# A change to a kernel

A Trainium2 kernel in raw Bass. Each change is traced through the code before it is run; then its result is given, and at the end why.

## The inputs

From the reference program:

~~~python
kernel_name = 'mk_xattn_seq_d4_seqx_r4_80d237'
~~~

The reference program's inputs, by name, type and shape:

~~~text
x: float32 [4, 512, 512]
ctx_2048: float32 [4, 512, 512]
mask_Bx1xSxS2_ff0: float32 [4, 1, 512, 512]
mask_1x1xSxS2_fc1: float32 [1, 1, 512, 512]
mask_Bx1xSxS2_ff1: float32 [4, 1, 512, 512]
L0_xattn_Wq: float32 [512, 512]
L0_xattn_bq: float32 [512]
L0_xattn_Wk: float32 [512, 128]
L0_xattn_bk: float32 [128]
L0_xattn_Wv: float32 [512, 128]
L0_xattn_bv: float32 [128]
L0_xattn_Wo: float32 [512, 512]
L0_xattn_bo: float32 [512]
L0_xattn_gamma: float32 [512]
L0_xattn_beta: float32 [512]
L1_xattn_ln1_s: float32 [512]
L1_xattn_ln1_b: float32 [512]
L1_xattn_w_qkv: float32 [512, 1536]
L1_xattn_b_qkv: float32 [1536]
L1_xattn_w_ao: float32 [512, 512]
L1_xattn_b_ao: float32 [512]
L1_xattn_ln2_s: float32 [512]
L1_xattn_ln2_b: float32 [512]
L1_xattn_w_q: float32 [512, 512]
L1_xattn_b_q: float32 [512]
L1_xattn_w_kv: float32 [512, 1024]
L1_xattn_b_kv: float32 [1024]
L1_xattn_w_co: float32 [512, 512]
L1_xattn_b_co: float32 [512]
L1_xattn_ln3_s: float32 [512]
L1_xattn_ln3_b: float32 [512]
L1_xattn_w1: float32 [512, 2048]
L1_xattn_b1: float32 [2048]
L1_xattn_w2: float32 [2048, 512]
L1_xattn_b2: float32 [512]
L2_xattn_ln1_w: float32 [512]
L2_xattn_ln1_b: float32 [512]
L2_xattn_ln2_w: float32 [512]
L2_xattn_ln2_b: float32 [512]
L2_xattn_maa_x: float32 [512]
L2_xattn_maa_w1: float32 [512, 160]
L2_xattn_maa_w2: float32 [5, 32, 512]
L2_xattn_maa_stack: float32 [1, 5, 512]
L2_xattn_time_decay: float32 [512]
L2_xattn_td_w1: float32 [512, 64]
L2_xattn_td_w2: float32 [64, 512]
L2_xattn_u: float32 [32, 16, 1]
L2_xattn_Wr: float32 [512, 512]
L2_xattn_Wk: float32 [512, 512]
L2_xattn_Wv: float32 [512, 512]
L2_xattn_Wg: float32 [512, 512]
L2_xattn_Wo: float32 [512, 512]
L2_xattn_gn_w: float32 [512]
L2_xattn_gn_b: float32 [512]
L2_xattn_ffn_maa_k: float32 [512]
L2_xattn_ffn_maa_r: float32 [512]
L2_xattn_Wfk: float32 [512, 512]
L2_xattn_Wfr: float32 [512, 512]
L2_xattn_Wfv: float32 [512, 512]
L3_xattn_ln1_w: float32 [512]
L3_xattn_ln1_b: float32 [512]
L3_xattn_ln2_w: float32 [512]
L3_xattn_ln2_b: float32 [512]
L3_xattn_maa_x: float32 [512]
L3_xattn_maa_w1: float32 [512, 160]
L3_xattn_maa_w2: float32 [5, 32, 512]
L3_xattn_maa_stack: float32 [5, 512]
L3_xattn_time_decay: float32 [512]
L3_xattn_decay_w1: float32 [512, 64]
L3_xattn_decay_w2: float32 [64, 512]
L3_xattn_faaaa: float32 [32, 16]
L3_xattn_Wr: float32 [512, 512]
L3_xattn_Wk: float32 [512, 512]
L3_xattn_Wv: float32 [512, 512]
L3_xattn_Wg: float32 [512, 512]
L3_xattn_Wo: float32 [512, 512]
L3_xattn_gn_w: float32 [512]
L3_xattn_gn_b: float32 [512]
L3_xattn_ffn_maa_k: float32 [512]
L3_xattn_ffn_maa_r: float32 [512]
L3_xattn_ffn_Wk: float32 [512, 512]
L3_xattn_ffn_Wr: float32 [512, 512]
L3_xattn_ffn_Wv: float32 [512, 512]
~~~

## The kernel

This version passes the check below. Parts that the changes do not touch are left out, as marked.

~~~python
from contextlib import ExitStack
import concourse.bass as bass
from concourse import mybir
F32 = mybir.dt.float32
F32R = mybir.dt.float32r
ALU = mybir.AluOpType
ACT = mybir.ActivationFunctionType
AX = mybir.AxisListType
P = 128
B, L, H = 4, 512, 512
C = H // P
FFN = 4
WSLOTS = 3
RING = 3
RING0 = 4
# ... lines 16 to 29 left out
for _layer in (2, 3):
    BLOCKS += [f'{n}_{_layer}' for n in ('small', 'k', 'r', 'v', 'g', 'o', 'fk', 'fr', 'fv')]
# ... lines 32 to 39 left out
    def reach(self, *label):
        self.count += 1
        assert label not in self.marks, label
        self.marks[label] = self.count
        return self.sem, 1
    def when(self, *label):
        return self.sem, (self.known[label] if self.known is not None else 1)
class Ring:
    def __init__(self, known):
        self.labels, self.known = [], known
    def take(self, *label):
        self.labels.append(label)
        n = len(self.labels) - 1
        return RING0 + n % RING, self.labels[n - RING] if n >= RING else None
    def bank(self, *label):
        return RING0 + (self.known[label] if self.known is not None else 0) % RING
SIGNALS = ['tile_ready', 'scores_ready', 'context_ready', 'mlp_ready', 'fresh_ready',
           'act_emptied', 'dve_emptied', 'exp_done', 'act_done', 'scores_taken', 'dve_done', 'inverse_done',
           'pool_done', 'normalised']
LOADS = ['x_in', 'xT_in', 'ctx_in', 'rows_in', 'mask0_in', 'mask1_in', 'mask2_in', 's0_in', 'mixers_in', 'stack0', 'stack1', 'x_stored']
def build(nc, a, known, samples=B):
# ... lines 61 to 110 left out
    xa, at = place('xa', [P, C, L + 1], at)
# ... lines 112 to 117 left out
    act_hi, at = place('act_hi', [P, 3, C, L], at, F32R)
    act_lo, _ = place('act_lo', [P, 4, C, L], low_z - 16 * C * L, F32R)
# ... lines 120 to 151 left out
    gT, at = place('gT', [P, C, L], at)
# ... lines 153 to 163 left out
    recT, _ = place('recT', [P, C, L], low_z - 16 * C * L)
    with ExitStack() as stack:
        ps = stack.enter_context(nc.psum_tensor('ps', [P, 8, 512], F32))
# ... lines 167 to 169 left out
        ring = Ring((known or {}).get('ring'))
        S = sig
        tile_ready, act_emptied, dve_emptied = S['tile_ready'], S['act_emptied'], S['dve_emptied']
        act_done, dve_done, pool_done = S['act_done'], S['dve_done'], S['pool_done']
# ... lines 174 to 184 left out
        with nc.Block() as block:
# ... lines 186 to 189 left out
            def _(dve):
                for k, (n, s) in enumerate((('bq0', 0.25), ('bq1', 32.0 ** -0.5), ('bq2', 32.0 ** -0.5))):
                    dve.tensor_scalar(scaled[:, k * C:(k + 1) * C], cols[:, COL[n]:COL[n] + C], s, None, ALU.mult)
        def evac_wait(pe, label):
            if label in (act_emptied.known or {}):
                pe.wait_ge(*act_emptied.when(*label))
            else:
                pe.wait_ge(*dve_emptied.when(*label))
        def take(pe, *label):
            bank, before = ring.take(*label)
            if before is not None:
                evac_wait(pe, before)
            return ps[:, bank, :]
# ... lines 203 to 220 left out
        for l in (2, 3):
            LAST |= {f'small_{l}': ('decay', l, 3), f'k_{l}': ('kp', l, 3),
                     f'r_{l}': ('rp', l, 3), f'v_{l}': ('vp', l, 3), f'g_{l}': ('gp', l, 2), f'o_{l}': ('wo', l, 3),
                     f'fk_{l}': ('fk', l, 3), f'fr_{l}': ('fr', l, 3), f'fv_{l}': ('fv', l, 3)}
        MLP_ORDER = [n for n in BLOCKS if n.startswith(('up', 'down'))]
        SPLIT = {n: (mlp_w, k) for k, n in enumerate(MLP_ORDER)}
        for l in (2, 3):
            SPLIT |= {f'{n}_{l}': (ffn_w, k) for k, n in enumerate(('o', 'fk', 'fr', 'fv'))}
# ... lines 229 to 239 left out
        def act_w(act, name, *first):
            buf, k = SPLIT[name]
            w_wait(act, name)
            if k >= 2:
                order = MLP_ORDER if buf is mlp_w else [f'{n}_{name[-1]}' for n in ('o', 'fk', 'fr', 'fv')]
                act.wait_ge(*used(order[k - 2]))
            for w in first:
                act.wait_ge(*w)
            nc.scalar.activation(w_parts(name)[0], weights(name), ACT.Copy).then_inc(*act_done.reach('whi', name))
# ... lines 249 to 255 left out
        def dve_w(dve, name):
            dve.wait_ge(*act_done.when('whi', name))
            high, low = w_parts(name)
            nc.vector.tensor_tensor(low, weights(name), high.bitcast(F32), ALU.subtract).then_inc(*dve_done.reach('wlo', name))
# ... lines 260 to 269 left out
        def to_N3(pe, tile, name, src, tc, fin=None, ready=None, begins=True, ends=True):
            for fc in range(C):
                if ready is not None:
                    ready(fc)
                for k, (w, x_) in enumerate(three(w_parts(name), src)):
                    m = nc.tensor.matmul(tile, x_[:, fc, tc * P:(tc + 1) * P], w[:, fc * H:(fc + 1) * H],
                                         start=(begins and fc == 0 and k == 0), stop=(ends and fc == C - 1 and k == 2))
            if fin is not None:
                m.then_inc(*fin)
            return m
# ... lines 280 to 287 left out
        def to_N(pe, tile, w, src, tc, n=H, base_=0, fin=None, ready=None):
            for fc in range(C):
                if ready is not None:
                    ready(fc)
                m = nc.tensor.matmul(tile[:, 0:n], src[:, fc, tc * P:(tc + 1) * P],
                                     w[:, fc * H + base_:fc * H + base_ + n], start=(fc == 0), stop=(fc == C - 1))
            m.then_inc(*fin)
        def dve_stats(dve, tag, tc):
            nc.vector.bn_stats(stats[:, tc, :], x[:, tc, :]).then_inc(*dve_done.reach('stats', tag, tc))
            dve.wait_ge(*dve_done.when('stats', tag, tc))
            nc.vector.bn_aggr(moments[:, tc, :], stats[:, tc, :]).then_inc(*dve_done.reach('moments', tag, tc))
        def dve_normalise(dve, tag, tc, out):
            dve.wait_ge(*pool_done.when('rstd', tag, tc))
            nc.vector.tensor_scalar(out[:, tc, :], x[:, tc, :], moments[:, tc, 0:1], rstd[:, tc:tc + 1],
                                    ALU.subtract, ALU.mult).then_inc(*dve_done.reach('xn', tag, tc))
        def dve_norm(dve, tag, out, before, after=None):
            for tc in range(C + 1):
                if tc < C:
                    before(tc)
                    dve_stats(dve, tag, tc)
                if tc > 0:
                    dve_normalise(dve, tag, tc - 1, out)
                    if after is not None:
                        after(tc - 1)
        def pool_norm(pool, tag, eps, tiles=range(C)):
            for tc in tiles:
                pool.wait_ge(*dve_done.when('moments', tag, tc))
                nc.gpsimd.tensor_scalar(varep[:, tc:tc + 1], moments[:, tc, 1:2], 1.0, eps, ALU.mult, ALU.add)\
                    .then_inc(*pool_done.reach('varep', tag, tc))
                pool.wait_ge(*pool_done.when('varep', tag, tc))
                nc.gpsimd.tensor_tensor(rstd[:, tc:tc + 1], varep[:, tc:tc + 1], minus_half[:, 0:1], ALU.pow)\
                    .then_inc(*pool_done.reach('rstd', tag, tc))
        def pe_turn(pe, tag, src, what, wait, matrix=None):
            for c in range(C):
                tile = take(pe, what, tag, c)
                for t in range(C):
                    wait(pe, c, t)
                    m = nc.tensor.transpose(tile[:, t * P:(t + 1) * P], src[:, t, c * P:(c + 1) * P],
                                            (ident if matrix is None else matrix)[:, :])
                m.then_inc(*tile_ready.reach(what, tag, c))
        def pe_norm_turn(pe, tag, src):
            def wait(pe, c, t):
# ... lines 330 to 337 stand in the diff
                if parts:
                    act.wait_ge(*act_emptied.when('lnT', tag, c))
                    nc.scalar.activation(hi[:, c, :], out[:, c, :], ACT.Copy).then_inc(*act_done.reach('srcT_hi', c))
        class Attention:
            def __init__(self, tag, hd, groups, vcols, vblk, voff, qblk, kblk, koff, src, oblk, bq, bk, scale, mask, rowbv, rowbo):
                self.tag, self.hd, self.groups, self.vcols = tag, hd, groups, vcols
                self.vblk, self.voff, self.qblk, self.kblk, self.koff = vblk, voff, qblk, kblk, koff
                self.src, self.oblk, self.bq, self.bk, self.scale, self.mask = src, oblk, bq, bk, scale, mask
                self.kt = 3 * hd
                self.rowbv, self.rowbo = rowbv, rowbo
                self.shared = groups == 8
                self.heads = 4 * groups
                self.owner = 'adad' if self.shared else 'aaaa'
            def qi(self, g):
                return g if self.shared else g % 2
            def ki(self, g):
                return 2 + g % 2
            def parts(self, kind, g):
                if kind == 'k' and self.shared:
                    return khi0[:, :], klo0[:, :]
                idx = self.qi(g) if kind == 'q' else self.ki(g)
                return hi[:, idx, :], lo[:, idx, :]
        cross_src = ctxT
        A0 = Attention(0, 16, 8, 128, 'kv0', 128, 'q0', 'kv0', 0, cross_src, 'o0', 0, 'bk0', 0.25, maskA, 0, 1)
        A1 = Attention(1, 32, 4, 512, 'v1', 0, 'q1', 'k1', 0, srcT, 'o1', 1, 'bk1', 32.0 ** -0.5, maskB, 0, 1)
        A2 = Attention(2, 32, 4, 512, 'v2', 0, 'q2', 'k2', 0, cross_src, 'o2', 2, 'bk2', 32.0 ** -0.5, maskA, 2, 3)
        def pe_q(pe, A, g, fcs=range(C), tile=None, ready=None):
            tile = take(pe, 'q', A.tag, g) if tile is None else tile
            to_T(pe, tile, weights(A.qblk), srcT, g, fcs=fcs, ready=ready, fin=tile_ready.reach('q', A.tag, g) if C - 1 in fcs else None)
            return tile
        def pe_k(pe, A, g, fcs=range(C), tile=None, ready=None):
            label = ('k', A.tag) if A.shared else ('k', A.tag, g)
            tile = take(pe, *label) if tile is None else tile
            to_T(pe, tile, weights(A.kblk), A.src, 0 if A.shared else g, base_=A.koff, fcs=fcs, ready=ready,
                 fin=tile_ready.reach(*label) if C - 1 in fcs else None)
            return tile
        def pe_values(pe, A, tiles=range(C)):
            w_wait(pe, A.vblk)
            for tc in tiles:
                to_N(pe, take(pe, 'v', A.tag, tc), weights(A.vblk), A.src, tc, n=A.vcols, base_=A.voff,
                     fin=tile_ready.reach('v', A.tag, tc))
        def pe_queries(pe, A, chunks=None):
# ... lines 380 to 382 left out
            for g in (range(4 if A.shared else 2) if chunks is None else chunks):
                pe_q(pe, A, g, ready=(lambda fc: pe.wait_ge(*act_emptied.when('lnT', f'ln{A.tag}', fc))) if A.tag > 0 and g == 0 else None)
        def pe_attention(pe, A):
# ... lines 386 to 404 left out
            for n in range(A.heads + LAG + 1):
# ... lines 406 to 412 left out
                for half in range(2):
                    pair = (2 * half, 2 * half + 1)
                    if n < A.heads and not (A.shared and half == 1):
                        for qc in (range(C) if A.shared else pair):
# ... lines 417 to 421 left out
                            nc.tensor.matmul(ps[:, qc, :], qstack[0:A.kt, g % 2, i, qc * P:(qc + 1) * P],
                                             kstack[0:A.kt, g % 2, 0 if A.shared else i, :], start=True, stop=True)\
# ... lines 424 to 439 left out
                    if 0 <= m < A.heads:
                        for kc in pair:
                            tile = take(pe, 'pT', t, m, kc)
# ... lines 443 to 451 left out
            for tc in range(C):
                to_N(pe, take(pe, 'out', t, tc), weights(A.oblk), oT, tc, fin=tile_ready.reach('out', t, tc),
# ... lines 454 to 487 left out
        def act_split(act, A, kind, g):
# ... lines 489 to 497 left out
            nc.scalar.activation(split[:, s, :], ps[:, ring.bank(*label), :], ACT.Identity, bias=bias,
                                 scale=A.scale if kind == 'q' else 1.0).then_inc(*act_emptied.reach(*label))
            if not A.shared and g >= 2:
                act.wait_ge(sems[f'stack{g % 2}'], stack_total(A, g - 2))
            act.wait_ge(*act_emptied.when(*label))
            nc.scalar.activation(A.parts(kind, g)[0], split[:, s, :], ACT.Copy).then_inc(*act_done.reach(f'{kind}hi', t, g))
        last_split = {}
        def pool_split(pool, A, kind, g):
            t, s = A.tag, 0 if kind == 'q' else 1
            high, low = A.parts(kind, g)
# ... lines 508 to 510 left out
        def act_attention(act, A):
# ... lines 512 to 521 left out
            def empty(m, kc):
# ... lines 523 to 527 left out
                nc.scalar.activation(pT[:, m % 4, kc, :], ps[:, ring.bank('pT', t, m, kc), :], ACT.Copy)\
                    .then_inc(*act_emptied.reach('pT', t, m, kc))
# ... lines 530 to 552 left out
        def dve_values(dve, A, tiles):
# ... lines 554 to 556 left out
            for tc in tiles:
                dve.wait_ge(*tile_ready.when('v', t, tc))
                tile = ps[:, ring.bank('v', t, tc), :]
# ... lines 560 to 571 left out
        def dve_attention(dve, A):
# ... lines 573 to 598 left out
            def times_mask(n, half):
                two = slice(2 * half, 2 * half + 2)
                dve.wait_ge(*S['scores_ready'].when(t, n, 2 * half + 1))
                nc.vector.tensor_tensor(ps[:, two, :], ps[:, two, :], A.mask[:, two, :], ALU.mult)\
                    .then_inc(*S['scores_taken'].reach(t, n, half))
            def empty(m, kc):
# ... lines 605 to 607 left out
                nc.vector.tensor_copy(pT[:, m % 4, kc, :], ps[:, ring.bank('pT', t, m, kc), :])\
# ... lines 609 to 627 left out
        def residual(dve, t, tc):
            dve.wait_ge(*pool_done.when('biased', t, tc))
            dve.wait_ge(*tile_ready.when('out', t, tc))
            nc.vector.tensor_tensor(x[:, tc, :], ps[:, ring.bank('out', t, tc), :], x[:, tc, :], ALU.add)\
# ... lines 632 to 638 left out
        def pool_attention(pool, A):
# ... lines 640 to 646 left out
            for n in range(1, A.heads + 1):
# ... lines 648 to 653 left out
                for qc in range(C):
                    pool.wait_ge(*S['inverse_done'].when(t, n - 1, qc // 2))
                    p = probs[:, (n - 1) % PSLOTS, qc, :]
                    nc.gpsimd.tensor_scalar(p, p, row_inv[:, (n - 1) % PSLOTS, qc:qc + 1], 1.0, ALU.mult, ALU.mult)\
                        .then_inc(*S['normalised'].reach(t, n - 1, qc))
        def pool_neg(pool, A):
# ... lines 660 to 663 left out
            for qc in range(C):
                ins = nc.gpsimd.tensor_scalar(neg[:, qc, :], A.mask[:, qc, :], -1.0, 10000.0, ALU.add, ALU.mult)
# ... lines 666 to 668 left out
        HI_AT = {'xk2': 0, 'xr2': 1, 'gated': 2, 'kk': 2}
        def mix_wait(eng, l, name, c):
            eng.wait_ge(*(dve_done if c == C - 1 and name != 'g' else pool_done).when('mix', l, name, c))
        def pe_rwkv(pe, l):
# ... lines 673 to 675 left out
            FIRST = {'k': 3, 'r': OBANK, 'v': 2}
# ... lines 677 to 683 left out
            def decay_in(fc, mixed):
                src = mix[:, MIX_AT['w'], fc, :] if mixed else xa[:, fc, 1:L + 1]
# ... lines 686 to 691 left out
            def mixing(name, c):
                f = MIX_ROW[name]
                if c == 0:
                    pe.wait_ge(*dve_done.when('z_lo', l, name))
                    pe.wait_ge(*(act_emptied.when('z', l, int(f == 4)) if name in 'vg' else act_done.when('z_hi2', l, name)))
                tile = take(pe, 'mix', l, name, c)
                nc.tensor.matmul(tile, MIX_W[l][0:96, f * H + c * P:f * H + (c + 1) * P], zstack[0:96, f, :],
                                 start=True, stop=True).then_inc(*tile_ready.reach('mix', l, name, c))
            def project(hg, name, fcs=range(C)):
                if hg == 0 and 0 in fcs:
                    w_wait(pe, f'{name}_{l}')
                tile = take(pe, f'{name}p', l, hg) if hg > 0 else ps[:, FIRST[name], :]
# ... lines 704 to 725 left out
            pe.wait_ge(*act_emptied.when('td', l))
            for c in range(C):
                nc.tensor.matmul(take(pe, 'decay', l, c), small[0:64, SMALL_TD2 + c * P:SMALL_TD2 + (c + 1) * P], tdh[:, :],
# ... lines 729 to 734 left out
            def gate(c):
                if c == 0:
                    w_wait(pe, f'g_{l}')
                to_T(pe, take(pe, 'gp', l, c), weights(f'g_{l}'), mix[:, MIX_AT['g']], c, fin=tile_ready.reach('gp', l, c),
                     ready=(lambda fc: mix_wait(pe, l, 'g', fc)) if c == 0 else None)
            def values_to_tokens(hg):
                pe.wait_ge(*act_emptied.when('vp', l, hg))
                tile = take(pe, 'vt', l, hg)
# ... lines 743 to 746 left out
            def pair_sums(hg, level):
# ... lines 748 to 750 left out
                bank, src = ((0, rk0[:, :]), (1, rk1[:, :]), (2, rk2[:, :, :, :]))[level]
                nc.tensor.matmul(ps[:, bank, 0:256 if level == 1 else 512], head_sum[:, :], src, start=True, stop=True)\
                    .then_inc(*tile_ready.reach('sums', l, hg, level))
            def pair_sums4(hg):
                pe.wait_ge(*dve_done.when('rk', l, hg, 4))
                for part in range(2):
                    nc.tensor.matmul(take(pe, 'sums4', l, hg, part), head_sum[:, :], rk4[:, 2 * part:2 * part + 2, :, :],
# ... lines 758 to 778 left out
            def keys_to_tokens(hg):
                pe.wait_ge(*dve_done.when('k8', l, hg))
                tile = take(pe, 'kt', l, hg)
                for tc in range(C):
                    m = nc.tensor.transpose(tile[:, tc * P:(tc + 1) * P], kT[:, hg % 2, tc * P:(tc + 1) * P], ident[:, :])
                m.then_inc(*tile_ready.reach('kt', l, hg))
            def fresh_state(hg):
                for level in range(3):
                    pe.wait_ge(*dve_emptied.when('sums', l, hg, level))
                pe.wait_ge(*act_emptied.when('vt', l, hg))
                pe.wait_ge(*act_emptied.when('kt', l, hg))
# ... lines 790 to 798 left out
            def from_state(hg):
                pe.wait_ge(*dve_done.when('r8', l, hg))
# ... lines 801 to 821 left out
            def variance(hg):
                pe.wait_ge(*act_done.when('sqT', l, hg))
                tile = take(pe, 'var', l, hg)
# ... lines 825 to 828 left out
            def roots_to_features(hg):
                pe.wait_ge(*(dve_done if hg == C - 1 else pool_done).when('rstd_j', l, hg))
                tile = take(pe, 'rs', l, hg)
# ... lines 832 to 835 left out
            def wo(fc, tiles=range(C)):
# ... lines 837 to 840 left out
                for tc in tiles:
                    for k, (w, x_) in enumerate(three(w_parts(f'o_{l}'), (act_hi[:, 2], act_lo[:, 2]))):
# ... lines 843 to 848 left out
                    project(hg + 1, 'krv'[n])
                else:
                    gate(n)
            for hg in range(C):
                values_to_tokens(hg)
                pair_sums(hg, 0)
                pair_sums(hg, 1)
                middle(hg, 0)
                if hg > 0:
                    tokens_to_y(hg - 1)
                pair_sums(hg, 2)
                keys_to_tokens(hg)
                if hg > 0:
                    variance(hg - 1)
                fresh_state(hg)
                pair_sums4(hg)
                bonus_low(hg)
                middle(hg, 1)
                if hg == C - 1:
                    gate(C - 1)
                if hg > 0:
                    roots_to_features(hg - 1)
                bonus_high(hg)
                from_state(hg)
                middle(hg, 2)
            wo(0, (0, 1))
            tokens_to_y(C - 1)
            wo(0, (2, 3))
            variance(C - 1)
            wo(1)
            roots_to_features(C - 1)
            wo(2)
            wo(3)
            pe_norm_turn(pe, f'f{l}', xn2)
            parts_wait(pe, f'fk_{l}')
            for fc in range(C):
                pe.wait_ge(*dve_done.when('xk2_lo', l, fc))
                for c in range(C):
                    for k, (w, x_) in enumerate(three(w_parts(f'fk_{l}'), (act_hi[:, 0], act_lo[:, 1]))):
                        m = nc.tensor.matmul(ps[:, c, :], w[:, fc * H + c * P:fc * H + (c + 1) * P], x_[:, fc, :],
                                             start=(fc == 0 and k == 0), stop=(fc == C - 1 and k == 2), skip_group_check=True)
                    if fc == C - 1:
# ... lines 891 to 907 stand in the diff
                        dve.wait_ge(*pool_done.when('prev', tag))
                    nc.vector.tensor_tensor(sx[:, c, :], xa[:, c, 0:L], xa[:, c, 1:L + 1], ALU.subtract)\
                        .then_inc(*dve_done.reach('sx', tag, c))
                for k, (at_, name, out_label) in enumerate(mixes):
                    for c in range(C + 1):
# ... lines 913 to 919 stand in the diff
                                .then_inc(*dve_done.reach(out_label, l, c))
                        if c > 0 and then is not None:
                            then(out_label, c - 1, at_)
            shift_mix(f'a{l}', ((1, 'maa_x', 'xin'),))
            if l == 2:
                dve.wait_ge(sems['s0_in'], 16)
                nc.vector.tensor_reduce(smean[:, :], s0[:, :, :], AX.X, ALU.add).then_inc(*dve_done.reach('s0_sum'))
                dve.wait_ge(*dve_done.when('s0_sum'))
                nc.vector.tensor_scalar(smean[:, :], smean[:, :], 1.0 / HS, None, ALU.mult).then_inc(*dve_done.reach('s0_mean'))
                dve.wait_ge(*dve_done.when('s0_mean'))
                nc.vector.tensor_tensor(s0c[:, :, :], s0[:, :, :], smean[:, :].unsqueeze(2).to_broadcast([P, C, HS]),
                                        ALU.subtract).then_inc(*dve_done.reach('s0c'))
            def mixed(name, chunks=range(C)):
                for c in chunks:
                    dve.wait_ge(*tile_ready.when('mix', l, name, c))
                    if name == 'v':
                        dve.wait_ge(*tile_ready.when('z', l, 1))
                    if name == 'g':
                        dve.wait_ge(*tile_ready.when('td', l))
                    nc.vector.scalar_tensor_tensor(mix[:, MIX_AT[name], c, :], ps[:, ring.bank('mix', l, name, c), :],
                                                   col(f'maa_{name}_{l}', c), sx[:, c, :], ALU.add, ALU.mult)\
                        .then_inc(*dve_emptied.reach('mix', l, name, c))
                    if c == C - 1 and name not in 'gw':
                        dve.wait_ge(*dve_emptied.when('mix', l, name, c))
                        m = mix[:, MIX_AT[name], c, :]
                        nc.vector.tensor_tensor(m, m, xa[:, c, 1:L + 1], ALU.add).then_inc(*dve_done.reach('mix', l, name, c))
            def z_low(name):
                dve.wait_ge(*act_done.when('z_hi', l, name))
                nc.vector.tensor_tensor(zstack[32:64, MIX_ROW[name], :], z[:, 'wkrvg'.index(name) % 2, :],
                                        zstack[0:32, MIX_ROW[name], :].bitcast(F32), ALU.subtract)\
                    .then_inc(*dve_done.reach('z_lo', l, name))
            z_low('w')
            z_low('k')
            mixed('w')
            z_low('r')
            mixed('k')
            z_low('v')
            mixed('r')
            mixed('v')
            z_low('g')
            def tokens(ap, t):
                return ap.rearrange('p (b two t) -> p b two t', two=2, t=t)
            def times(out, in0, in1, *label):
                nc.vector.tensor_tensor(out, in0, in1, ALU.mult).then_inc(*dve_done.reach(*label))
            def pair_products(hg):
                s = hg % 2
                k, r = kT[:, s, :], rT[:, s, :]
                dve.wait_ge(*act_emptied.when('kp', l, hg))
                dve.wait_ge(*act_emptied.when('rp', l, hg))
                if hg > 0:
                    dve.wait_ge(*S['context_ready'].when('low', l, hg - 1))
                nc.vector.scalar_tensor_tensor(rk0[:, :], r, col(f'u_{l}', hg), k, ALU.mult, ALU.mult)\
# ... lines 972 to 1002 left out
                times(r4[:, :, 1, :], r4[:, :, 1, :], w[:, :, 0].unsqueeze(2).to_broadcast(wide), 'r8', l, hg)
            def bonus(hg, level):
                v = vT[:, hg % 2, :]
                dve.wait_ge(*act_emptied.when('vp', l, hg))
                if level < 4:
# ... lines 1008 to 1015 left out
                    nc.vector.tensor_tensor(out, i0, i1, ALU.mult).then_inc(*dve_emptied.reach('sums', l, hg, level))
                    return
                for part in range(2):
                    dve.wait_ge(*tile_ready.when('sums4', l, hg, part))
                    two = slice(2 * part, 2 * part + 2)
                    i0 = ps[:, ring.bank('sums4', l, hg, part), :].rearrange('p (s b t) -> p s b t', s=2, t=4)
                    i1 = tokens(v, 4)[:, :, 0, two].rearrange('p b s -> p s b').unsqueeze(3).to_broadcast([P, 2, L // 8, 4])
                    nc.vector.tensor_tensor(rk4[:, two, :, :], i0, i1, ALU.mult)\
                        .then_inc(*dve_emptied.reach('sums4', l, hg, part))
            def states(hg):
                dve.wait_ge(*act_done.when('other', l, hg))
                for tc in range(C):
                    cut = slice(64 * tc, 64 * tc + 64)
                    ins = nc.vector.scalar_tensor_tensor(
                        fresh[:, 16 * tc:16 * tc + 16, :].rearrange('p (r b) j -> p r (b j)', r=4), ps[:, 0:4, cut],
                        masks[:, 12:13], other[:, :, cut], ALU.mult, ALU.add)
# ... lines 1032 to 1034 left out
                for j in range(HS):
                    ins = nc.vector.tensor_tensor_scan(entry[:, 1:NB, j], w8[:, hg, 0:NB - 1], fresh[:, 0:NB - 1, j],
                                                       s0c[:, hg, j:j + 1], ALU.mult, ALU.add)
                ins.then_inc(*dve_done.reach('states', l, hg))
            def spread(hg):
# ... lines 1040 to 1042 left out
                nc.vector.tensor_scalar(pairs[:, :, 1, :], entry[:, :, :], masks[:, 13:14], None, ALU.mult)\
                    .then_inc(*dve_done.reach('pairs', l, hg))
            def own_block(hg):
                dve.wait_ge(*act_done.when('y_tok', l, hg))
                y = y_tok[:, :, :, :].rearrange('p q t x -> p q (t x)')
                for b4 in range(1, 4):
                    if b4 > 1:
                        dve.wait_ge(*dve_done.when('y_tok', l, hg, b4 - 1))
                    nc.vector.scalar_tensor_tensor(y, ps[:, 0:4, b4 * P:(b4 + 1) * P], masks[:, b4:b4 + 1], y, ALU.mult, ALU.add)\
                        .then_inc(*dve_done.reach('y_tok', l, hg, b4))
            def variance_out(hg):
                dve.wait_ge(*tile_ready.when('var', l, hg))
                nc.vector.tensor_scalar(hvar[:, :, :], ps[:, ring.bank('var', l, hg), 0:C * HEADS], 1.0 / HS, 1e-5,
                                        ALU.mult, ALU.add).then_inc(*dve_emptied.reach('var', l, hg))
            def inverse_root(hg):
                dve.wait_ge(*act_done.when('root', l, hg))
                nc.vector.reciprocal(hinv[:, :, :], hroot[:, :, :]).then_inc(*dve_done.reach('root_inverse', l, hg))
                dve.wait_ge(*dve_done.when('root_inverse', l, hg))
                nc.vector.tensor_tensor(hinv[:, :, :], hvar[:, :, :], hinv[:, :, :], ALU.mult).then_inc(*dve_done.reach('root_other', l, hg))
                dve.wait_ge(*dve_done.when('root_other', l, hg))
                nc.vector.tensor_tensor(hinv[:, :, :], hinv[:, :, :], hroot[:, :, :], ALU.add).then_inc(*dve_done.reach('root_twice', l, hg))
                dve.wait_ge(*dve_done.when('root_twice', l, hg))
                nc.vector.reciprocal(hinv[:, :, :], hinv[:, :, :]).then_inc(*dve_done.reach('inverse_root', l, hg))
                dve.wait_ge(*dve_done.when('inverse_root', l, hg))
                nc.vector.tensor_scalar(rstd_j[:, :, :, :], hinv[:, :, :].unsqueeze(3).to_broadcast([P, C, HEADS, HS]), 2.0, None,
                                        ALU.mult).then_inc(*dve_done.reach('rstd_j', l, hg))
            def normalise(hg):
                dve.wait_ge(*tile_ready.when('rs', l, hg))
                nc.vector.scalar_tensor_tensor(yn[:, hg, :], yT[:, :], col(f'gn_w_{l}', hg), ps[:, ring.bank('rs', l, hg), :],
                                               ALU.mult, ALU.mult).then_inc(*dve_emptied.reach('rs', l, hg))
            def gated(c):
                dve.wait_ge(*act_emptied.when('gp', l, c))
                dve.wait_ge(*dve_emptied.when('rs', l, c))
                nc.vector.scalar_tensor_tensor(mix[:, 2, c, :], yn[:, c, :], col(f'gn_b_{l}', c), gT[:, c, :], ALU.add, ALU.mult)\
                    .then_inc(*dve_done.reach('gated', l, c))
            def low_part(name, c, place_):
                dve.wait_ge(*act_done.when(name + '_hi', l, c))
                nc.vector.tensor_tensor(act_lo[:, place_, c, :], mix[:, place_, c, :],
                                        act_hi[:, HI_AT[name], c, :].bitcast(F32), ALU.subtract)\
                    .then_inc(*dve_done.reach(name + '_lo', l, c))
            mixed('g')
            for hg in range(C):
                pair_products(hg)
                for level in range(3):
                    bonus(hg, level)
                if hg > 0:
                    variance_out(hg - 1)
                if hg == C - 1:
                    dve_w(dve, f'o_{l}')
                bonus(hg, 4)
                states(hg)
                spread(hg)
                if hg > 0:
                    normalise(hg - 1)
                if hg == C - 1:
                    gated(0)
                    low_part('gated', 0, 2)
                own_block(hg)
# ... lines 1101 to 1113 stand in the diff
                dve.wait_ge(*dve_done.when('wo', l, tc))
            dve_norm(dve, f'f{l}', xn2, add_wo)
            shift_mix(f'f{l}', ((1, 'ffn_k', 'xk2'), (2, 'ffn_r', 'xr2')), low_part)
            for c in range(C):
                low_part('kk', c, 3)
            if l == 2:
                dve.wait_ge(*act_done.when('mix_w', 3))
                nc.vector.tensor_tensor(mix_w3[64:96, :], mixers3[64:96, :], mix_w3[64:96, :].bitcast(F32), ALU.subtract)\
                    .then_inc(*dve_done.reach('mix_w', 3))
# ... lines 1123 to 1129 stand in the diff
                    .then_inc(*dve_done.reach('x', l, tc))
                dve.wait_ge(*dve_done.when('x', l, tc))
            if l == 2:
                dve_norm(dve, 'a3', xn2, add_ffn)
            else:
                for tc in range(C):
                    add_ffn(tc)
        def act_mixers(act, l):
            act.wait_ge(sems['mixers_in'], 16 * (l - 1))
            nc.scalar.activation(MIX_W[l][:, :], MIXERS[l][:, :], ACT.Copy).then_inc(*act_done.reach('mix_w', l))
        def act_rwkv(act, l):
            act_norm(act, f'a{l}', xa, f'ln1_w_{l}', f'ln1_b_{l}', shift=1)
            def mixer_in(name):
                k, f = 'wkrvg'.index(name), MIX_ROW[name]
                part, row = (0, 32 * f) if f < 4 else (1, 0)
                act.wait_ge(*tile_ready.when('z', l, part))
                src = ps[row:row + 32, part, :]
                if k >= 2:
                    act.wait_ge(*dve_done.when('z_lo', l, 'wkrvg'[k - 2]))
                nc.scalar.activation(z[:, k % 2, :], src, ACT.Tanh).then_inc(*act_done.reach('z', l, name))
                nc.scalar.activation(zstack[0:32, f, :], src, ACT.Tanh).then_inc(*act_done.reach('z_hi', l, name))
                fin = act_emptied.reach('z', l, part) if name in 'vg' else act_done.reach('z_hi2', l, name)
                nc.scalar.activation(zstack[64:96, f, :], src, ACT.Tanh).then_inc(*fin)
            FIRST = {'k': 3, 'r': OBANK, 'v': 2}
            def heads_in(hg, names=('k', 'v', 'r')):
                for name in names:
                    out = {'k': kT, 'v': vT, 'r': rT}[name]
                    act.wait_ge(*tile_ready.when(f'{name}p', l, hg))
                    bank = FIRST[name] if hg == 0 else ring.bank(f'{name}p', l, hg)
                    nc.scalar.activation(out[:, hg % 2, :], ps[:, bank, :], ACT.Copy)\
                        .then_inc(*act_emptied.reach(f'{name}p', l, hg))
            def high_part(name, c, place_, ready):
                act.wait_ge(*ready)
                nc.scalar.activation(act_hi[:, HI_AT[name], c, :], mix[:, place_, c, :], ACT.Copy)\
                    .then_inc(*act_done.reach(name + '_hi', l, c))
            for name in 'wkrv':
                mixer_in(name)
            act.wait_ge(*tile_ready.when('td', l))
            nc.scalar.activation(tdh[:, :], ps[0:64, 2, :], ACT.Tanh).then_inc(*act_emptied.reach('td', l))
            mixer_in('g')
            heads_in(0, 'k')
            for c in range(C + 1):
                if c < C:
                    act.wait_ge(*tile_ready.when('decay', l, c))
                    nc.scalar.activation(decay[:, c, :], ps[:, ring.bank('decay', l, c), :], ACT.Exp, bias=col(f'decay_{l}', c))\
                        .then_inc(*act_emptied.reach('decay', l, c))
                if c > 0:
                    act.wait_ge(*act_emptied.when('decay', l, c - 1))
# ... lines 1178 to 1181 left out
            def gate_in(c):
                act.wait_ge(*tile_ready.when('gp', l, c))
                nc.scalar.activation(gT[:, c, :], ps[:, ring.bank('gp', l, c), :], ACT.Silu)\
                    .then_inc(*act_emptied.reach('gp', l, c))
# ... lines 1186 to 1194 left out
                nc.scalar.activation(y_tok[:, :, :, :].rearrange('p q t x -> p q (t x)'), ps[:, 0:4, 0:P], ACT.Identity,
                                     scale=masks[:, 0:1]).then_inc(*act_done.reach('y_tok', l, hg))
            def y_out(hg):
                act.wait_ge(*S['context_ready'].when('y', l, hg))
                if hg > 0:
                    act.wait_ge(*dve_emptied.when('rs', l, hg - 1))
                nc.scalar.activation(sqT[:, :], ps[:, OBANK, :], ACT.Square).then_inc(*act_done.reach('sqT', l, hg))
                nc.scalar.activation(yT[:, :], ps[:, OBANK, :], ACT.Copy).then_inc(*act_done.reach('yT', l, hg))
            def value_blocks(hg):
                act.wait_ge(*tile_ready.when('vt', l, hg))
                if hg > 0:
                    act.wait_ge(*S['fresh_ready'].when(l, hg - 1))
                for b4 in range(4):
                    out = v_blocks[:, :, :, :, b4, :].rearrange('p t q two j -> p (t q two) j')
                    ins = nc.scalar.activation(out, ps[:, ring.bank('vt', l, hg), :].rearrange('p (x j) -> p x j', j=HS),
                                               ACT.Identity, scale=masks[:, b4:b4 + 1])
                    ins.then_inc(*(act_emptied.reach('vt', l, hg) if b4 == 3 else act_done.reach('v_block', l, hg, b4)))
            def spread(hg):
                act.wait_ge(*dve_done.when('states', l, hg))
                if hg > 0:
                    act.wait_ge(*tile_ready.when('yt', l, hg - 1))
                nc.scalar.activation(pairs[:, :, 0, :], entry[:, :, :], ACT.Identity, scale=masks[:, 12:13])\
                    .then_inc(*act_done.reach('pairs', l, hg))
            for hg in range(C):
                value_blocks(hg)
                if hg == C - 1:
                    act_w(act, f'o_{l}')
                middle(hg, 0)
                if hg > 0:
                    y_out(hg - 1)
                act.wait_ge(*tile_ready.when('kt', l, hg))
                nc.scalar.activation(k_tok[:, :, :], ps[:, ring.bank('kt', l, hg), :], ACT.Copy)\
                    .then_inc(*act_emptied.reach('kt', l, hg))
                act.wait_ge(*S['fresh_ready'].when(l, hg))
                nc.scalar.activation(other[:, :, :], ps[:, 0:4, 256:512], ACT.Identity,
                                     scale=masks[:, 13:14]).then_inc(*act_done.reach('other', l, hg))
                middle(hg, 1)
                if hg == C - 1:
                    gate_in(C - 1)
                spread(hg)
                if hg == C - 1:
                    high_part('gated', 0, 2, dve_done.when('gated', l, 0))
# ... lines 1237 to 1251 stand in the diff
            for c in range(C):
                high_part('xr2', c, 2, dve_done.when('xr2', l, c))
            act_w(act, f'fv_{l}')
            for c in range(C):
                act.wait_ge(*tile_ready.when('fk', l, c))
                nc.scalar.activation(mix[:, 3, c, :], ps[:, c, :], ACT.Relu).then_inc(*act_emptied.reach('fk', l, c))
                act.wait_ge(*act_emptied.when('fk', l, c))
                nc.scalar.activation(mix[:, 3, c, :], mix[:, 3, c, :], ACT.Square).then_inc(*act_done.reach('kk', l, c))
# ... lines 1260 to 1272 stand in the diff
            pool_norm(pool, f'a{l}', 1e-5)
            previous(f'a{l}', 1)
            def add_xa(name, c):
                pool.wait_ge(*dve_emptied.when('mix', l, name, c))
                m = mix[:, MIX_AT[name], c, :]
                nc.gpsimd.tensor_tensor(m, m, xa[:, c, 1:L + 1], ALU.add).then_inc(*pool_done.reach('mix', l, name, c))
            for name in 'krv':
                for c in range(C - 1):
                    add_xa(name, c)
            def decays(hg):
                pool.wait_ge(*act_done.when('w', l, hg))
                for out, in_, label in ((w2, decay, 'w2'), (w4, w2, 'w4'), (w8, w4, 'w8')):
                    two = in_[:, hg, :].rearrange('p (b two) -> p b two', two=2)
                    nc.gpsimd.tensor_tensor(out[:, hg, :], two[:, :, 0], two[:, :, 1], ALU.mult)\
                        .then_inc(*pool_done.reach(label, l, hg))
                    pool.wait_ge(*pool_done.when(label, l, hg))
            def first_entry(hg):
                if hg == 0:
                    pool.wait_ge(*dve_done.when('s0c'))
                    pool.wait_ge(*dve_emptied.when('mix', l, 'g', C - 1))
                else:
                    pool.wait_ge(*act_done.when('pairs', l, hg - 1))
                    pool.wait_ge(*dve_done.when('pairs', l, hg - 1))
                nc.gpsimd.tensor_copy(entry[:, 0, :], s0c[:, hg, :]).then_inc(*pool_done.reach('entry0', l, hg))
            def inverse_root(hg):
                pool.wait_ge(*dve_emptied.when('var', l, hg))
                nc.gpsimd.tensor_tensor(hinv[:, :, :], hvar[:, :, :], minus_half[:, :].rearrange('p (a b) -> p a b', b=HEADS),
                                        ALU.pow).then_inc(*pool_done.reach('inverse_root', l, hg))
                pool.wait_ge(*pool_done.when('inverse_root', l, hg))
                if hg > 0:
                    pool.wait_ge(*tile_ready.when('rs', l, hg - 1))
                nc.gpsimd.tensor_copy(rstd_j[:, :, :, :], hinv[:, :, :].unsqueeze(3).to_broadcast([P, C, HEADS, HS]))\
                    .then_inc(*pool_done.reach('rstd_j', l, hg))
            decays(0)
            first_entry(0)
            pool.wait_ge(*dve_done.when('r8', l, 0))
            for c in range(C):
                add_xa('g', c)
            for hg in range(1, C):
                decays(hg)
            for hg in range(1, C):
# ... lines 1314 to 1317 left out
            pool_w(pool, f'fr_{l}')
            pool_w(pool, f'fv_{l}')
# ... lines 1320 to 1335 left out
        with nc.Fori(0, samples) as b:
# ... lines 1337 to 1342 left out
            with nc.Block() as block:
                @block.tensor
                def _(pe):
# ... lines 1346 to 1355 left out
                    def up(i):
                        parts_wait(pe, f'up_{i}')
                        for c in range(C):
                            to_T3(pe, take(pe, 'up', i, c), f'up_{i}', (hi, lo), c, tile_ready.reach('up', i, c),
                                  ready=(lambda fc: pe.wait_ge(*dve_done.when('srcT_lo', fc))) if (i, c) == (0, 0) else None)
                    def down(i):
                        parts_wait(pe, f'down_{i}')
                        src = hidden_hi[:, i % 2], hidden_lo[:, i % 2]
                        for tc in range(C):
                            m = to_N3(pe, ps[:, tc, :], f'down_{i}', src, tc, begins=(i == 0), ends=(i == FFN - 1),
# ... lines 1366 to 1377 left out
                def _(act):
                    act_attention(act, A0)
                    act_norm(act, 'ln1', srcT, 'ln1_s', 'ln1_b')
# ... lines 1381 to 1385 left out
                    act_norm(act, 'ln2', srcT, 'ln2_s', 'ln2_b')
                    act_attention(act, A2)
                    act_w(act, 'up_0', S['scores_ready'].when(2, 15, C - 1))
                    act_norm(act, 'ln3', srcT, 'ln3_s', 'ln3_b', parts=True)
                    act_w(act, 'up_1')
                    for k, name in enumerate(MLP_ORDER):
                        if name.startswith('up'):
                            i = int(name[-1])
                            for c in range(C):
# ... lines 1395 to 1397 left out
                                nc.scalar.activation(hidden[:, c, :], ps[:, ring.bank('up', i, c), :],
                                                     ACT.Gelu_apprx_tanh, bias=col(f'b1_{i}', c))\
                                    .then_inc(*act_emptied.reach('up', i, c))
                                act.wait_ge(*act_emptied.when('up', i, c))
# ... lines 1402 to 1405 left out
                        if k + 2 < len(MLP_ORDER):
                            act_w(act, MLP_ORDER[k + 2])
# ... lines 1408 to 1411 left out
                def _(dve):
                    dve_attention(dve, A0)
                    def affine(tc):
                        dve.wait_ge(*dve_done.when('xn', 'ln0', tc))
                        nc.vector.tensor_tensor(xn[:, tc, :], xn[:, tc, :], rows[:, 2, :], ALU.mult)\
# ... lines 1417 to 1540 left out
    out['ring'] = {label: n for n, label in enumerate(ring.labels)}
# ... lines 1542 to 1548 left out
def _arrays(v):
# ... lines 1550 to 1575 left out
    for l in (2, 3):
# ... lines 1577 to 1584 left out
        for n, w in (('k', g('Wk')), ('r', g('Wr')), ('v', g('Wv')), ('g', g('Wg')), ('o', g('Wo')),
                     ('fk', wf['k']), ('fr', wf['r']), ('fv', wf['v'])):
# ... lines 1587 to 1621 left out
~~~

## The check

Each version is built for the chip and then run in the instruction-level simulator with its race detector on. The run must end, and the outputs must be finite and agree with the reference within bounds. A version can fail by a data race, a semaphore race, a deadlock, NaN or inf, wrong values, a read of memory that it has not written, or a refusal by the build. The simulator fills memory that was never written with NaN and refuses most reads of bytes that still belong to an earlier tile.

## Change 1, to the kernel above

~~~diff
--- before.py
+++ after.py
@@ -330,8 +330,8 @@
                 if c == 0:
                     pe.wait_ge(*dve_done.when('xn', tag, t))
             pe_turn(pe, tag, src, 'lnT', wait)
-        def act_norm(act, tag, out, wcol, bcol, shift=0, parts=False):
-            for c in range(C):
+        def act_norm(act, tag, out, wcol, bcol, shift=0, parts=False, chunks=range(C)):
+            for c in chunks:
                 act.wait_ge(*tile_ready.when('lnT', tag, c))
                 nc.scalar.activation(out[:, c, shift:shift + L], ps[:, ring.bank('lnT', tag, c), :], ACT.Identity,
                                      bias=col(bcol, c), scale=col(wcol, c)).then_inc(*act_emptied.reach('lnT', tag, c))
@@ -891,17 +891,18 @@
                         m.then_inc(*tile_ready.reach('fk', l, c))
             parts_wait(pe, f'fr_{l}')
             for tc in range(C):
-                to_N3(pe, take(pe, 'fr', l, tc), f'fr_{l}', (act_hi[:, 1], act_lo[:, 2]), tc, tile_ready.reach('fr', l, tc),
+                to_N3(pe, ps[:, RING0 + tc, :], f'fr_{l}', (act_hi[:, 1], act_lo[:, 2]), tc, tile_ready.reach('fr', l, tc),
                       ready=(lambda fc: pe.wait_ge(*dve_done.when('xr2_lo', l, fc))) if tc == 0 else None)
             parts_wait(pe, f'fv_{l}')
             for tc in range(C):
-                to_N3(pe, take(pe, 'fv', l, tc), f'fv_{l}', (act_hi[:, 2], act_lo[:, 3]), tc, tile_ready.reach('fv', l, tc),
+                to_N3(pe, ps[:, tc, :], f'fv_{l}', (act_hi[:, 2], act_lo[:, 3]), tc, tile_ready.reach('fv', l, tc),
                       ready=(lambda fc: pe.wait_ge(*dve_done.when('kk_lo', l, fc))) if tc == 0 else None)
+            pe.wait_ge(*act_emptied.when('fr', l, C - 1))
         def dve_rwkv(dve, l):
             def shift_mix(tag, mixes, then=None):
                 def shift(c):
                     dve.wait_ge(*act_emptied.when('lnT', tag, c))
-                    if c % 2:
+                    if c % 2 and tag[0] == 'a':
                         dve.wait_ge(*pool_done.when('sx', tag, c))
                         return
                     if c == 0:
@@ -913,7 +914,7 @@
                         if c < C:
                             if k == 0:
                                 shift(c)
-                                if c % 2 == 0:
+                                if c % 2 == 0 or tag[0] == 'f':
                                     dve.wait_ge(*dve_done.when('sx', tag, c))
                             nc.vector.scalar_tensor_tensor(mix[:, at_, c, :], sx[:, c, :], col(f'{name}_{l}', c),
                                                            xa[:, c, 1:L + 1], ALU.mult, ALU.add)\
@@ -1101,13 +1102,13 @@
             gated(1)
             gated(2)
             low_part('gated', 1, 2)
+            dve_w(dve, f'fk_{l}')
             low_part('gated', 2, 2)
             variance_out(C - 1)
             inverse_root(C - 1)
             normalise(C - 1)
             gated(C - 1)
             low_part('gated', C - 1, 2)
-            dve_w(dve, f'fk_{l}')
             def add_wo(tc):
                 dve.wait_ge(*tile_ready.when('wo', l, tc))
                 nc.vector.tensor_tensor(x[:, tc, :], ps[:, tc, :], x[:, tc, :], ALU.add).then_inc(*dve_done.reach('wo', l, tc))
@@ -1123,7 +1124,7 @@
             def add_ffn(tc):
                 dve.wait_ge(*act_emptied.when('fr', l, tc))
                 dve.wait_ge(*tile_ready.when('fv', l, tc))
-                nc.vector.tensor_tensor(recT[:, tc, :], ps[:, ring.bank('fv', l, tc), :], gT[:, tc, :], ALU.mult)\
+                nc.vector.tensor_tensor(recT[:, tc, :], ps[:, tc, :], gT[:, tc, :], ALU.mult)\
                     .then_inc(*dve_emptied.reach('fv', l, tc))
                 dve.wait_ge(*dve_emptied.when('fv', l, tc))
                 nc.vector.tensor_tensor(x[:, tc, :], x[:, tc, :], recT[:, tc, :], ALU.add)\
@@ -1237,15 +1238,17 @@
                 y_tokens(hg)
                 middle(hg, 2)
             high_part('gated', 1, 2, dve_done.when('gated', l, 1))
+            act_w(act, f'fk_{l}', dve_done.when('r8', l, C - 1), tile_ready.when('kt', l, C - 1))
             y_out(C - 1)
             high_part('gated', 2, 2, dve_done.when('gated', l, 2))
             act.wait_ge(*dve_emptied.when('var', l, C - 1))
             nc.scalar.activation(hroot[:, :, :], hvar[:, :, :], ACT.Sqrt).then_inc(*act_done.reach('root', l, C - 1))
-            act_w(act, f'fk_{l}', dve_done.when('r8', l, C - 1), tile_ready.when('kt', l, C - 1))
             high_part('gated', C - 1, 2, dve_done.when('gated', l, C - 1))
-            act_norm(act, f'f{l}', xa, f'ln2_w_{l}', f'ln2_b_{l}', shift=1)
-            for c in range(C):
-                high_part('xk2', c, 1, dve_done.when('xk2', l, c))
+            for c in range(C + 2):
+                if c < C:
+                    act_norm(act, f'f{l}', xa, f'ln2_w_{l}', f'ln2_b_{l}', shift=1, chunks=(c,))
+                if c >= 2:
+                    high_part('xk2', c - 2, 1, dve_done.when('xk2', l, c - 2))
             act_w(act, f'fr_{l}')
             if l == 2:
                 act_mixers(act, 3)
@@ -1260,13 +1263,13 @@
                 high_part('kk', c, 3, act_done.when('kk', l, c))
             for tc in range(C):
                 act.wait_ge(*tile_ready.when('fr', l, tc))
-                nc.scalar.activation(gT[:, tc, :], ps[:, ring.bank('fr', l, tc), :], ACT.Sigmoid)\
+                nc.scalar.activation(gT[:, tc, :], ps[:, RING0 + tc, :], ACT.Sigmoid)\
                     .then_inc(*act_emptied.reach('fr', l, tc))
         def pool_rwkv(pool, l):
             def previous(tag, token):
                 nc.gpsimd.tensor_copy(xa[:, :, 0:1], ctxT[:, :, token:token + 1]).then_inc(*pool_done.reach('prev', tag))
                 pool.wait_ge(*pool_done.when('prev', tag))
-                for c in (1, 3):
+                for c in (1, 3) if tag[0] == 'a' else ():
                     pool.wait_ge(*act_emptied.when('lnT', tag, c))
                     nc.gpsimd.tensor_tensor(sx[:, c, :], xa[:, c, 0:L], xa[:, c, 1:L + 1], ALU.subtract)\
                         .then_inc(*pool_done.reach('sx', tag, c))
~~~

### Trace

1. The diff, in order.
 - `act_norm` gains `chunks`, defaulting to `range(C)`.
 - `fr` on PE moves from ring tiles to `ps[:, RING0 + tc, :]`, banks 4 to 7. `fv` moves to `ps[:, tc, :]`, banks 0 to 3. PE ends with a wait on `act_emptied` `('fr', l, C - 1)`.
 - `shift_mix`: for tags starting with `f`, odd `sx` chunks are computed on DVE and waited on `dve_done`.
 - `dve_w` for `fk` moves ahead of `low_part('gated', 2, 2)`.
 - `add_ffn` reads bank `tc`.
 - `act_w` for `fk` moves ahead of `y_out(C - 1)`. `act_norm` for `f` interleaves with the `xk2` high parts, two chunks behind.
 - The sigmoid reads bank `RING0 + tc`.
 - Pool's `previous` makes odd `sx` only for `a` tags.

2. `fr`, banks 4 to 6. The removed `take` carried the wait on the earlier tenant. The last ring tenants are the four `lnT` tiles of `f{l}`. Can an ACT read of one overlap `fr`? PE reaches `fr` only after the `fk` loop waited on `xk2_lo` for fc 0 to 3. `xk2_lo` 3 follows `xk2` 3, which follows `shift(3)` and its wait on `act_emptied` `lnT` 3. ACT increments that semaphore in order, so `lnT` 0 to 2 are emptied too. The older tenants, `gp`, `var` and `rs`, were waited on when `lnT` took its tiles. Closed.

3. `fr` tc=3, bank 7. The ring covers 4, 5, 6 with `RING = 3`, so bank 7 is new to `fr`. Its other visible use is `OBANK`, whose value is not printed; it is taken as 7 here, the bank outside 0 to 3 and the ring. `y_out(C - 1)` reads it into `sqT` and `yT`. ACT then runs the `gated` and `xk2` high parts, and PE waits through `xk2_lo`, so both reads are over. The next use of `OBANK` is layer 3's first `r` projection, behind the added wait on `fr` 3. Closed.

4. `fv`, banks 0 to 3. These held `fk`, read by Relu. At tc=0, fc=0 PE waits `kk_lo` 0, which follows Relu and Square of chunk 0, so bank 0 is free. The other three `kk_lo` waits come in the same tc=0 pass, so banks 1 to 3 are free before tc=1 begins. Each tile starts with `start=True`. The Trainium skill's PSUM page says that flag clears the `has_written` bits of the whole bank in the quadrants written; only one group is open per bank here, so nothing else loses its bits. DVE reads bank `tc` after `tile_ready` `('fv', l, tc)`, while PE has moved to another bank.

5. After the layer. Do later tiles land on live `fr` or `fv`? The ring now remembers `lnT` f2 chunks as previous tenants, so a `take` for `a3` would not wait for `fr`. The added wait on `fr` 3 does, and ACT empties 0, 1, 2 first. For `fv`, layer 3's first writes to banks 0 to 3 need `xa` from `lnT` of `a3`. Those transposes wait on `xn` of all four `t`, and `add_ffn(tc)` precedes each `stats`. So all four `fv` reads end first. For layer 3 the sample's block ends.

6. `sx` on DVE. For `f2`, c=0: wait `lnT` 0, wait `prev`, subtract, wait `dve_done` `sx` 0, mix. c=1: the new condition skips the Pool branch, subtracts into `sx[:, 1, :]`, increments `dve_done` under `('sx', 'f2', 1)`, and the second condition waits on it. c=3 is the same. `prev` is waited on at c=0 and DVE waits in order, so column 0 of every chunk is present. Earlier readers of `sx` shown are DVE mixes. Does Pool overwrite `sx` or column 0 of `xa` for `a3` too early? `pool_norm` of `a3` waits on `moments` of `a3`, later on DVE than every `f2` subtract and mix. Closed. `for c in (1, 3) if ... else ():` parses as one conditional iterable.

7. ACT interleave. Trips: c=0 `lnT` 0; c=1 `lnT` 1; c=2 `lnT` 2 then `xk2_hi` 0; c=3 `lnT` 3 then `xk2_hi` 1; c=4 and c=5 finish 2 and 3. DVE: `xk2` 0, `xk2` 1, `low_part` 0 (needs `xk2_hi` 0), `xk2` 2, `low_part` 1, `xk2` 3, `low_part` 2, `low_part` 3. ACT at `xk2_hi` 0 needs `xk2` 0, which needs only `lnT` 0. At `xk2_hi` 1 it needs `xk2` 1, issued ahead of `low_part` 0. PE's `lnT` 3 take needs only `lnT` 0 emptied. No cycle.

8. An effect of step 7: `act_hi[:, 0]` and `act_lo[:, 1]` can be written while PE still transposes `xn2` for `lnT` 3. Do they share bytes with `xn2`? The placement of `xn2` is left out. The printed overlay at `low_z - 16 * C * L` puts `recT` on `act_lo[:, 0]`, a part no printed operand uses. Nothing printed shows an overlap.

9. `fk` split moved. `SPLIT` gives `fk` k=1, so no `used` wait. Both explicit waits, `r8` and `kt` of `C - 1`, move with it. What may still be running? ACT has just passed `gated` 1, so DVE is past `own_block(3)`; ACT's `y_tok` copy of head group 3 consumes `from_state`. Among the accesses live now and not before are reads of `y_tok` and `sqT` by PE and the write of `hvar` by `variance_out`. Whether `ffn_w` overlays these is in left-out lines; the waits name only the `kT`/`rT` stage. `yT` was already live at the old place.

10. Does that move deadlock? DVE `dve_w` waits `whi` of `fk`; ACT needs the weights of `fk`, which with `WSLOTS = 3` replace `v`, last used at `('vp', l, 3)`, long past. Then DVE's low part of `gated` 2 waits on ACT after `y_out(3)`, which needs `tokens_to_y(3)`; PE reaches that from `own_block` and `wo(0, (0, 1))`, whose inputs precede both. `wo(1)` needs `gated` 1 low, issued before `dve_w`. Closed. PE's final wait on `fr` 3 needs ACT past the `kk` high parts, which need only `fk`.

11. Labels: `fr` and `fv` keep their emptied labels, and no printed line still asks the ring for their bank or Pool for `sx` of `f`. Operands keep their engines.

12. The riskiest new access is `fr` writing banks without `take`; the `xk2_lo` waits close its start, and the added wait on `fr` 3 closes its end. Hidden overlays in steps 8 and 9 are the remaining doubt. The forecast is a pass.

Verdict before the run: it passes the check (chance of passing: 82 in 100).

### Result

The version passed the check. It also gave the right result on a Trainium2 chip.

## Why change 1 passed

A near version failed with a data race:

~~~text
PsumBankConflict: PSUM bank conflict (core 0): PE WRITE(ps) and the earlier Activation READ(ps) both use PSUM bank 6, partitions 0-31, and nothing orders them: the earlier instruction is Activation instruction #680 and engine PE is only synchronized with Activation instructions through #679.
Prior Instruction I-7694 : ACT Activation wait:S[tile_ready]>=431 out=[dt.float32@gT_124_set+1024:[[2048, 128], [1, 512]]] in=[dt.float32@ps_set+3072:[[4096, 128], [1, 512]], 0, 1, 0] func=ActivationFunctionType.Sigmoid  update:S[act_emptied]++1
[cut]
~~~

From that version to this one:

~~~diff
--- before.py
+++ after.py
@@ -898,4 +898,5 @@
                 to_N3(pe, ps[:, tc, :], f'fv_{l}', (act_hi[:, 2], act_lo[:, 3]), tc, tile_ready.reach('fv', l, tc),
                       ready=(lambda fc: pe.wait_ge(*dve_done.when('kk_lo', l, fc))) if tc == 0 else None)
+            pe.wait_ge(*act_emptied.when('fr', l, C - 1))
         def dve_rwkv(dve, l):
             def shift_mix(tag, mixes, then=None):
~~~

The version could most easily have broken where `fr` stops using `take`. It now writes `ps[:, RING0 + tc, :]`, yet the ring still remembers the `lnT` tiles of `f{l}` as the last tenants of banks 4 to 6. A later `take` therefore waits for an emptied `lnT`, not for the Sigmoid that reads `fr`. The line that keeps it right is `pe.wait_ge(*act_emptied.when('fr', l, C - 1))`.

The near version differs by that line alone. Its message names an Activation read at `ps_set+3072`: 3072 / 512 is bank 6, and `gT` offset 1024 / 512 is tc = 2, so this is the Sigmoid of `fr` tile 2, #680. PE was synchronized only through #679, likely the Sigmoid of tile 1. That fits the first transpose of `a3`: it waits for `xn` 0, which DVE issues after `add_ffn(1)` and its wait on `fr` 1. The printed part of the message does not name the PE instruction, so that pairing is likely.

The deciding rule is the PSUM page's: two engines may not touch one bank and quadrant unordered. Waiting for tile 3 covers tile 2, since ScalarE is strict FIFO.

The trace in hindsight. The forecast was right. Step 5 decided it: the ring "now remembers `lnT` f2 chunks as previous tenants" and the added wait on `fr` 3 covers the gap; the near version's message confirms this. Step 11's "Operands keep their engines" is too broad, since the odd `sx` chunks of the `f` tags move from Pool to DVE, as steps 1 and 6 say; nothing in the forecast rests on it. Step 3 guessed `OBANK` as 7. Step 5 took the end of layer 3 from left-out lines. Step 8 left open where `xn2` lies, and step 9 left open what `ffn_w` overlays and took from left-out lines that the `y_tok` copy consumes `from_state`. The pass settles the doubts of steps 8 and 9 for the simulator's run, and the chip's right result agrees; the layout itself stays unprinted.

To carry over. When a PSUM tile leaves a ring allocator for a fixed bank that the ring still hands out, check that the next `take` of that bank is ordered after the fixed tile's last reader, since the ring waits only for the tenant that it recorded.
